# A change to a kernel

A Trainium2 kernel in raw Bass. Each change is traced through the code before it is run; then its result is given, and at the end why.

## The inputs

The reference program's inputs, by name, type and shape:

~~~text
x: float32 [8, 256, 512]
ctx_2048: float32 [8, 256, 512]
L0_xattn_Wq: float32 [512, 512]
L0_xattn_Wk: float32 [128, 512]
L0_xattn_Wv: float32 [128, 512]
L0_xattn_Wfc: float32 [512, 512]
L0_xattn_bfc: float32 [512]
L0_ffn_gate_w: float32 [32, 512]
L0_ffn_Wg: float32 [32, 512, 192]
L0_ffn_Wu: float32 [32, 512, 192]
L0_ffn_Wd: float32 [32, 192, 512]
L0_ffn_cWg: float32 [16, 512, 128]
L0_ffn_cWu: float32 [16, 512, 128]
L0_ffn_cWd: float32 [16, 128, 512]
~~~

## The kernel

This version passes the check below. Parts that the changes do not touch are left out, as marked.

~~~python
from contextlib import ExitStack
import concourse.bass as bass
from concourse import mybir
ALU = mybir.AluOpType
ACT = mybir.ActivationFunctionType
AX = mybir.AxisListType
F32 = mybir.dt.float32
I32 = mybir.dt.int32
U32 = mybir.dt.uint32
BF16 = mybir.dt.bfloat16
F16 = mybir.dt.float16
P = 128
D = 512
C = D // P
NB, S = 8, 256
TT = S // P
NT = NB * TT
H, G, DH = 32, 8, 16
J = H // 2
EPS = 1e-5
DMA = 16
# ... lines 22 to 29 left out
ENTRY = 6
EARLY = ((6,), (7, 8), (9, 10), (11,))
CH = 4
# ... lines 33 to 39 stand in the diff
        sem = lambda n: ctx.enter_context(nc.semaphore(n))
        Wq, Wfc = sb("Wq", [P, C, D], F32), sb("Wfc", [P, C, D], F32)
        Wk, Wv = sb("Wk", [P, C, P], F32), sb("Wv", [P, C, P], F32)
        Bfc = sb("Bfc", [P, D], F32)
        ctxT = [sb(f"ctxT{i}", [P, C, S], F32) for i in range(2)]
        st6 = sb("st6", [P, NT, 6], F32)
        mv = sb("mv", [P, NT, 2], F32)
        eps = sb("eps", [P, 1], F32)
        lnv, root, rstd = sb("lnv", [P, NT], F32), sb("root", [P, NT], F32), sb("rstd", [P, NT], F32)
        fix = sb("fix", [P, 2, NT], F32)
        xn = sb("xn", [P, TT, D], F32)
        xnT = sb("xnT", [P, C, S], F32)
# ... lines 52 to 65 left out
        s1 = [ps(f"s1{i}", [P, TT, S]) for i in range(2)]
        stp = [ps(f"stp{i}", [P, TT, S]) for i in range(STP)]
# ... lines 68 to 73 stand in the diff
        x_loaded = [sem(f"x_loaded{n}") for n in range(len(GROUPS))]
        c_loaded = [sem(f"c_loaded{i}") for i in range(2)]
        ident_ready, vx_ready, kst_ready, mx_clear = sem("ident_ready"), sem("vx_ready"), sem("kst_ready"), sem("mx_clear")
        stats, var_ready, ln_ready, root_ready = sem("stats"), sem("var_ready"), sem("ln_ready"), sem("root_ready")
        fixed, rstd_ready = sem("fixed"), sem("rstd_ready")
        xn_ready, xb_ready = sem("xn_ready"), sem("xb_ready")
        xt_full, qp_full, k_full, v_full, mt_full = (sem(n) for n in ("xt_full", "qp_full", "k_full", "v_full", "mt_full"))
        ot_full, fc_full, ovt_full = sem("ot_full"), sem("fc_full"), sem("ovt_full")
        xt_empty, qp_empty, k_empty, v_empty = sem("xt_empty"), sem("qp_empty"), sem("k_empty"), sem("v_empty")
        mt_step, mt_empty = sem("mt_step"), sem("mt_empty")
        ov_empty, ovt_empty, ot_empty, fc_empty = sem("ov_empty"), sem("ovt_empty"), sem("ot_empty"), sem("fc_empty")
# ... lines 85 to 101 left out
        def head(j, r):
            return (2 * (j % CH) + r) * C + j // CH
        def maxima_of(b, j):
            if b == 0 and j < len(EARLY):
# ... lines 106 to 111 stand in the diff
        xv = x_in.rearrange("(t p) d -> p t d", p=P)
        @block.sync
        def _(sp):
            def load_x(k):
                t0, t1 = GROUPS[k]
                sp.dma_start(xs[:, t0:t1, :], xv[:, t0:t1, :]).then_inc(x_loaded[k], DMA)
            def load_ctx(b):
                sp.dma_start(ctxT[b % 2][:, :, :], ctx_in[b]).then_inc(c_loaded[b % 2], DMA)
            load_x(0)
            load_ctx(0)
            sp.dma_start(Wk[:, :, :], wk).then_inc(wk_loaded, DMA)
            sp.dma_start(Wq[:, :, :], wq).then_inc(wq_loaded, DMA)
            sp.dma_start(Wv[:, :, :], wv).then_inc(wv_loaded, DMA)
# ... lines 125 to 155 left out
            def stack_max(n):
                b, c = n // NC, n % NC
                sp.wait_ge(mt_empty, n + 1)
                for l in range(2):
# ... lines 160 to 165 stand in the diff
            stack_max(0)
            load_x(3)
            for b in range(NB):
                for j in range(0, J, CH):
# ... lines 170 to 182 left out
                    if j == CH and b == 0:
                        sp.dma_start(Bfc[:, :], bfc).then_inc(w_loaded, DMA)
# ... lines 185 to 190 stand in the diff
            pool.wait_ge(ident_ready, 1)
            pool.affine_select(out=ident[:, :], in_=ident[:, :], compare_op=ALU.not_equal, fill=1.0, base=0,
# ... lines 193 to 201 left out
            def add_bias(b):
                for t in range(TT):
                    tile = b * TT + t
                    pool.wait_ge(xn_ready, tile + 1)
                    pool.tensor_tensor(xs[:, tile, :], xs[:, tile, :], Bfc[:, :], ALU.add).then_inc(xb_ready, 1)
# ... lines 207 to 222 left out
            pool.wait_ge(w_loaded, 2 * DMA)
# ... lines 224 to 230 left out
        def _(act):
            def deviations(b):
                ts = slice(b * TT, b * TT + TT)
                act.wait_ge(var_ready, b + 1)
# ... lines 235 to 240 stand in the diff
            def x_evac(b, t):
                act.wait_ge(xt_full, b * TT + t + 1)
                act.copy(xnT[:, :, t * P:(t + 1) * P], turn_cols).then_inc(xt_empty, 1)
            def k_first(b):
# ... lines 245 to 247 left out
                act.copy(k3[b % 2][:, 0, :], turn[:, 0:S]).then_inc(k_hi, 1)
# ... lines 249 to 276 left out
            def exponentials(b, j):
                g = b * G + j // 2
                if j % 2 == 0 and g >= 2:
                    act.wait_ge(av_done, g - 1)
                for r in range(2):
                    n = b * H + 2 * j + r
                    act.wait_ge(st_ready, n + 1)
                    act.activation(pt[g % 2][:, 2 * (j % 2) + r, :, :], stp[n % STP][:, :, :], ACT.Exp,
                                   scale=DH ** -0.5).then_inc(exp_done, 1)
# ... lines 286 to 299 left out
            for b in range(NB):
                for j in range(J):
                    exponentials(b, j)
                    if b == 0 and j == 0:
# ... lines 304 to 309 stand in the diff
                        x_evac(b + 2, 1)
                    if j == 2 and b < NB - 1:
# ... lines 312 to 328 left out
        def _(dve):
# ... lines 330 to 354 left out
            def normalise(b, t):
                tile = b * TT + t
                if tile >= 2:
                    dve.wait_ge(xt_full, tile - 1)
                dve.tensor_scalar(xn[:, t, :], xs[:, tile, :], mv[:, tile, 0:1], rstd[:, tile:tile + 1],
                                  ALU.subtract, ALU.mult).then_inc(xn_ready, 1)
# ... lines 361 to 388 left out
            def split_max(n):
# ... lines 390 to 394 left out
                dve.scalar_tensor_tensor(nm[n % 2][:, 1, :], turn[0:4 * CH, 0:P], -1.0, nm[n % 2][:, 0, :],
                                         ALU.mult, ALU.subtract).then_inc(mt_empty, 1)
            def weigh(b, p):
# ... lines 398 to 402 left out
                dve.reciprocal(rec[pair % 2][:, :, :], v[:, :, DH:DH + 1]).then_inc(rec_done, 1)
                dve.wait_ge(rec_done, pair + 1)
                dst = o[b % 2][:, :, :].rearrange("p t (g c d) -> p t g c d", c=C, d=DH)[:, :, :, p, :]
                dve.tensor_tensor(dst, v[:, :, 0:DH].rearrange("p (t k) d -> p t k d", t=TT),
                                  rec[pair % 2][:, :, :].rearrange("p (t k) d -> p t k d", t=TT)
                                  .broadcast_to([P, TT, 2 * C, DH]), ALU.mult).then_inc(ovt_empty, 1)
            def add_out(b, t):
                tile = b * TT + t
                dve.wait_ge(xb_ready, tile + 1)
# ... lines 412 to 418 stand in the diff
            normalise(0, 1)
            k_split(0)
# ... lines 421 to 439 left out
            for b in range(NB):
                for j in range(J):
# ... lines 442 to 463 left out
                    if j in (11, 12) and b < NB - 3:
                        normalise(b + 3, j - 11)
                    if j == 14 and b < NB - 2:
# ... lines 467 to 472 stand in the diff
            weigh(NB - 1, 3)
            add_out(NB - 1, 0)
            add_out(NB - 1, 1)
        @block.tensor
        def _(pe):
            def transpose_x0(t):
                pe.wait_ge(xn_ready, t + 1)
                for c in range(C):
                    m = pe.transpose(x0_ps[t][:, c * P:(c + 1) * P], xn[:, t, c * P:(c + 1) * P], ident[:, :])
                m.then_inc(xt_full, 1)
            def transpose_x(b, t):
                pe.wait_ge(xn_ready, b * TT + t + 1)
                for c in range(C):
                    m = pe.transpose(turn[:, c * P:(c + 1) * P], xn[:, t, c * P:(c + 1) * P], ident[:, :])
                m.then_inc(xt_full, 1)
# ... lines 488 to 750 left out
            pe.wait_ge(fc_empty, (NB - 1) * TT)
# ... lines 752 to 754 left out
            pe.wait_ge(fc_empty, NB * TT - 1)
            project_out(NB - 1, 1, range(C))
E_, K_ = 32, 4
TILE = P
NS = (NT * P * K_) // TILE + E_
IL, IS = 192, 128
IW = IL + IS
IP = 3 * P
SMALL = 0.05
# ... lines 764 to 797 stand in the diff
        none = sb("none", [P, 1], F32)
# ... lines 799 to 963 stand in the diff
            def done(ins):
# ... lines 965 to 1068 stand in the diff
            done(dve.tensor_tensor(far[:, :], tabf[:, :], empty[:, :], ALU.add))
            done(dve.tensor_scalar(dst[:, :], far[:, :], 1.0, None, ALU.subtract))
def experts(nc, ident, xd, out, tabs, wts, W, w_loaded):
    tok, dst, slot_e, slot_buf, cum_i, turns = tabs
    with ExitStack() as ctx:
        sb = lambda n, s, d: ctx.enter_context(nc.sbuf_tensor(n, s, d))
        ps = lambda n, s: ctx.enter_context(nc.psum_tensor(n, s, F32))
        sem = lambda n: ctx.enter_context(nc.semaphore(n))
        idx = [sb(f"gidx{i}", [P, 1], U32) for i in range(2)]
# ... lines 1078 to 1085 left out
        xt_ps = [ps(f"xt_ps{i}", [P, 512]) for i in range(2)]
# ... lines 1087 to 1091 left out
        xt_full, xt_empty, gu_full = sem("xt_full2"), sem("xt_empty2"), sem("gu_full")
# ... lines 1093 to 1151 left out
            def x_evac(s, p):
                act.wait_ge(xt_full, s + 1)
                act.copy(xT[p][:, :, :], xt_ps[p][:, :].rearrange("p (c t) -> p c t", c=C)).then_inc(xt_empty, 1)
# ... lines 1155 to 1207 left out
        def _(pe):
# ... lines 1209 to 1255 left out
            down(last + 1, 1, pe.value_load(slot_buf[0:1, bass.ds(last + 1, 1)], min_val=0, max_val=NW - 1))
def build(nc, t, out):
    xd = nc.dram_tensor("xd", (NT * P, XW), F32, kind="Internal").ap()
# ... lines 1259 to 1271 stand in the diff
    import concourse.bacc as bacc
    from concourse.bass_utils import run_bass_kernel_spmd
# ... lines 1274 to 1279 left out
        both = lambda n: np.concatenate([a[f"L0_ffn_W{n}"], np.repeat(a[f"L0_ffn_cW{n}"], 2, axis=0)],
                                        axis=1 if n == "d" else 2)
# ... lines 1282 to 1302 left out
~~~

## The check

Each version is built for the chip and then run in the instruction-level simulator with its race detector on. The run must end, and the outputs must be finite and agree with the reference within bounds. A version can fail by a data race, a semaphore race, a deadlock, NaN or inf, wrong values, a read of memory that it has not written, or a refusal by the build. The simulator fills memory that was never written with NaN and refuses most reads of bytes that still belong to an earlier tile.

## Change 1, to the kernel above

~~~diff
--- before.py
+++ after.py
@@ -33,7 +33,7 @@
 NC = J // CH
 STP = 3
 VW = 2 * DH
-def attention(nc, x_in, ctx_in, wq, wk, wv, wfc, bfc, xs, st_new, ident):
+def attention(nc, x_in, ctx_in, wq, wk, wv, wfc, bfc, xs, ident, new, out, xd, kept, xd_stored):
     with ExitStack() as ctx:
         sb = lambda n, s, d: ctx.enter_context(nc.sbuf_tensor(n, s, d))
         ps = lambda n, s: ctx.enter_context(nc.psum_tensor(n, s, F32))
@@ -68,6 +68,11 @@
         ov = ps("ov", [P, 2, S])
         side, turn = ps("side", [P, 512]), ps("turn", [P, 512])
         turn_cols = turn[:, :].rearrange("p (c t) -> p c t", c=C)
+        st_new, mv_new, rstd_new = new
+        ln_new, root_new = sb("ln_new", [P, NT], F32), sb("root_new", [P, NT], F32)
+        fix_new = sb("fix_new", [P, 2, NT], F32)
+        new_stats, new_var, new_ln, new_root = sem("new_stats"), sem("new_var"), sem("new_ln"), sem("new_root")
+        new_fixed, new_rstd, new_normal = sem("new_fixed"), sem("new_rstd"), sem("new_normal")
         w_loaded, passed = sem("a_loaded"), sem("passed")
         wk_loaded, wv_loaded, wq_loaded = sem("wk_loaded"), sem("wv_loaded"), sem("wq_loaded")
         GROUPS = tuple(zip(X_BEGINS, X_BEGINS[1:] + (NT,)))
@@ -106,6 +111,8 @@
                 return [(0, m) for m in EARLY[j]]
             at = b * J + j + LEAD
             return [(at // J, at % J)] if at < NB * J else []
+        def new_tiles(b):
+            return [t for t in (2 * b - 3, 2 * b - 2) if t >= 0]
         def chunk_at(b, j):
             return b * NC + j // CH + 1
         block = ctx.enter_context(nc.Block())
@@ -160,6 +167,12 @@
                     for t in range(TT):
                         dst = qst[b % 2][ROWS_QK + l:ROWS_QK + l + 1, c::C, t * P:(t + 1) * P]
                         sp.dma_start(dst, nm[n % 2][t * G:(t + 1) * G, l, :]).then_inc(m_ready[n % 2], DMA)
+            def keep(tile):
+                sp.wait_ge(fc_empty, tile + 1)
+                sp.dma_start(out[tile * P:(tile + 1) * P, :], xs[:, tile, :]).then_inc(kept[tile % 2], DMA)
+            def store_normal(tile):
+                sp.wait_ge(new_normal, tile + 1)
+                sp.dma_start(xd[tile * P:(tile + 1) * P, 0:D], xs[:, tile, :]).then_inc(xd_stored, DMA)
             stack_k0()
             for c in range(C):
                 stack_q0(c)
@@ -185,6 +198,16 @@
                         sp.dma_start(Wfc[:, :, :], wfc).then_inc(w_loaded, DMA)
                     if j == 2 * CH and b + 4 < NB:
                         load_x(b + 4)
+                    if j == CH and b >= 2:
+                        keep(2 * b - 3)
+                    if j == CH and b >= 3:
+                        store_normal(2 * b - 5)
+                    if j == 2 * CH and b >= 2:
+                        store_normal(2 * b - 4)
+                    if j == 3 * CH and b >= 1:
+                        keep(2 * b - 2)
+            for tile in range(2 * NB - 3, 2 * NB):
+                keep(tile)
         @block.gpsimd
         def _(pool):
             pool.memset(ident[:, :], 0.0).then_inc(ident_ready, 1)
@@ -235,6 +258,12 @@
                 act.activation(lnv[:, ts], mv[:, ts, 1], ACT.Ln, bias=eps[:, :]).then_inc(ln_ready, 1)
                 act.wait_ge(ln_ready, b + 1)
                 act.activation(root[:, ts], lnv[:, ts], ACT.Exp, scale=-0.5).then_inc(root_ready, 1)
+            def new_deviations(b):
+                ts = slice(new_tiles(b)[0], new_tiles(b)[-1] + 1)
+                act.wait_ge(new_var, b)
+                act.activation(ln_new[:, ts], mv_new[:, ts, 1], ACT.Ln, bias=eps[:, :]).then_inc(new_ln, 1)
+                act.wait_ge(new_ln, b)
+                act.activation(root_new[:, ts], ln_new[:, ts], ACT.Exp, scale=-0.5).then_inc(new_root, 1)
             def x0_evac(t):
                 act.wait_ge(xt_full, t + 1)
                 act.copy(xnT[:, :, t * P:(t + 1) * P], x0_ps[t].rearrange("p (c t) -> p c t", c=C)).then_inc(xt_empty, 1)
@@ -304,6 +333,8 @@
                         q_first(1, 1)
                     if j == 0 and b < NB - 2:
                         x_evac(b + 2, 0)
+                    if j == 0 and b >= 2:
+                        new_deviations(b - 1)
                     if j == 1 and b:
                         ov_evac(b - 1, 3)
                     if j == 2 and b < NB - 2:
@@ -412,7 +443,28 @@
                 dve.wait_ge(fc_full, tile + 1)
                 dve.tensor_tensor(xs[:, tile, :], side[:, :], xs[:, tile, :], ALU.add).then_inc(fc_empty, 1)
                 dve.wait_ge(fc_empty, tile + 1)
-                dve.bn_stats(st_new[:, tile, :], xs[:, tile, :])
+                dve.bn_stats(st_new[:, tile, :], xs[:, tile, :]).then_inc(new_stats, 1)
+            def new_moments(b):
+                for t in new_tiles(b):
+                    dve.wait_ge(new_stats, t + 1)
+                    m = dve.bn_aggr(mv_new[:, t, :], st_new[:, t, :])
+                m.then_inc(new_var, 1)
+            def new_refine(b):
+                ts = slice(new_tiles(b)[0], new_tiles(b)[-1] + 1)
+                dve.wait_ge(new_root, b)
+                dve.scalar_tensor_tensor(fix_new[:, 0, ts], mv_new[:, ts, 1], EPS, root_new[:, ts], ALU.add,
+                                         ALU.mult).then_inc(new_fixed, 1)
+                dve.wait_ge(new_fixed, 2 * b - 1)
+                dve.scalar_tensor_tensor(fix_new[:, 1, ts], fix_new[:, 0, ts], -0.5, root_new[:, ts], ALU.mult,
+                                         ALU.mult).then_inc(new_fixed, 1)
+                dve.wait_ge(new_fixed, 2 * b)
+                dve.scalar_tensor_tensor(rstd_new[:, ts], fix_new[:, 1, ts], 1.5, root_new[:, ts], ALU.add,
+                                         ALU.mult).then_inc(new_rstd, 1)
+                dve.wait_ge(new_rstd, b)
+            def new_normalise(tile):
+                dve.wait_ge(kept[tile % 2], (tile // 2 + 1) * DMA)
+                dve.tensor_scalar(xs[:, tile, :], xs[:, tile, :], mv_new[:, tile, 0:1], rstd_new[:, tile:tile + 1],
+                                  ALU.subtract, ALU.mult).then_inc(new_normal, 1)
             moments(0)
             refine(0)
             normalise(0, 0)
@@ -467,6 +519,14 @@
                         q_split(b + 2, 1)
                     if j == 14:
                         weigh(b, 2)
+                    if j == 2 and b >= 2:
+                        new_refine(b - 1)
+                    if j == 2 and b >= 3:
+                        new_normalise(2 * b - 5)
+                    if j == 7 and b >= 2:
+                        new_normalise(2 * b - 4)
+                    if j == 15 and 1 <= b < NB - 1:
+                        new_moments(b)
                     for b1, j1 in maxima_of(b, j):
                         row_max(b1, j1)
             add_out(NB - 2, 1)
@@ -764,34 +824,38 @@
 NW = 4
 GW = C * 2 * IW
 WW = GW + 3 * D
-NX = 4
+LATE = 2 * NB - 5
+GT = 4
+NG = NT // GT
 XW = D + E_
 def load_expert(sp, wts, W, loaded, i, p):
     e = i * NW + p
     sp.dma_start(W[:, p, :], wts[bass.ds(e, 1)].rearrange("e p n -> (e p) n")).then_inc(loaded[p], DMA)
-def route(nc, gate_w, xs, st6, ident, xd, out, tabs, wts, W, w_loaded):
+def route(nc, gate_w, xs, ident, new, xd, out, tabs, wts, W, w_loaded, kept, xd_stored):
     tok, dst, slot_e, slot_buf, cum_i, turns = tabs
     with ExitStack() as ctx:
         sb = lambda n, s, d: ctx.enter_context(nc.sbuf_tensor(n, s, d))
         ps = lambda n, s: ctx.enter_context(nc.psum_tensor(n, s, F32))
         sem = lambda n: ctx.enter_context(nc.semaphore(n))
+        st, mv, rstd = new
         gw = sb("gw", [P, C, E_], F32)
-        mv = sb("r_mv", [P, NT, 2], F32)
-        eps, std, rstd = sb("r_eps", [P, 1], F32), sb("r_std", [P, NT], F32), sb("r_rstd", [P, NT], F32)
-        xn = [sb(f"r_xn{i}", [P, D], F32) for i in range(NX)]
-        xnT = [sb(f"r_xnT{i}", [P, C, P], F32) for i in range(2)]
-        lgT = [sb(f"lgT{i}", [E_, P], F32) for i in range(2)]
+        eps = sb("r_eps", [P, 1], F32)
+        ln, root, fix = sb("r_ln", [P, NT], F32), sb("r_root", [P, NT], F32), sb("r_fix", [P, 2, NT], F32)
+        xl = sb("xl", [P, NT - LATE, D], F32)
+        xnT = [sb(f"r_xnT{i}", [P, C, GT * P], F32) for i in range(2)]
+        parts = [sb(f"parts{i}", [P, GT * P], F32) for i in range(2)]
+        ident4 = sb("ident4", [P, E_], F32)
         lg = sb("lg", [P, NT, E_], F32)
         top, idx = sb("top", [P, NT, 8], F32), sb("idx", [P, NT, 8], U32)
         d4, e4 = sb("d4", [P, NT, K_], F32), sb("e4", [P, NT, K_], F32)
         s4, r4 = sb("s4", [P, NT, 1], F32), sb("r4", [P, NT, 1], F32)
         idf = sb("idf", [P, NT, K_], F32)
         w4 = sb("w4", [P, NT, K_], F32)
-        wx = sb("wx", [P, NT, K_, E_], F32)
-        wa, wb, wrow = (sb(n, [P, NT, E_], F32) for n in ("wa", "wb", "wrow"))
+        wx = sb("wx", [P, GT, K_, E_], F32)
+        wa, wb = sb("wa", [P, GT, E_], F32), sb("wb", [P, GT, E_], F32)
+        wrow = sb("wrow", [P, NT, E_], F32)
         zeros = sb("r_zeros", [P, D], F32)
         iota_e = sb("iota_e", [P, E_], F32)
-        iota_j = sb("iota_j", [P, NT - 1], F32)
         iota_s = sb("iota_s", [P, NS], F32)
         iota_r = sb("iota_r", [P, P], F16)
         iota_q = sb("iota_q", [P, NS], F16)
@@ -799,165 +863,191 @@
         number = sb("number", [P, NT], F32)
         oh = sb("oh", [P, NT, K_, E_], F32)
         pr = sb("pr", [P, NT, K_, E_], F32)
-        m1, m2 = sb("m1", [P, NT, E_], F32), sb("m2", [P, NT, E_], F32)
+        m1, m2 = sb("m1", [P, GT, E_], F32), sb("m2", [P, GT, E_], F32)
         mask = sb("mask", [P, NT, E_], BF16)
         upper = sb("upper", [P, P], BF16)
         ones = sb("ones", [P, P], BF16)
-        cmp_n = sb("cmp_n", [P, E_, NT - 1], F32)
-        n_e = sb("n_e", [P, E_], F32)
+        up, n_tiles = sb("up", [P, E_], I32), sb("n_tiles", [P, E_], I32)
         sl, cum, base, zero = (sb(n, [P, E_], F32) for n in ("sl", "cum", "base", "zero"))
-        pos = sb("pos", [P, NT, E_], F32)
-        destf = sb("destf", [P, NT, K_], F32)
-        qi, ri = sb("qi", [P, NT, K_], I32), sb("ri", [P, NT, K_], I32)
-        qf, rf = sb("qf", [P, NT, K_], F32), sb("rf", [P, NT, K_], F32)
-        desti = sb("desti", [P, NT, K_], I32)
+        placef = sb("placef", [P, NT, K_], F32)
+        place, ri, ji = (sb(n, [P, NT, K_], I32) for n in ("place", "ri", "ji"))
+        rf, jf, bf, qf = (sb(n, [P, NT, K_], F32) for n in ("rf", "jf", "bf", "qf"))
         end_x, end = sb("end_x", [E_, E_], F32), sb("end", [E_, 1], F32)
         past = sb("past", [E_, NS], BF16)
         sef = sb("sef", [P, NS], F32)
-        ohr, rown = ([sb(f"{n}{i}", [P, K_, P], F16) for i in range(2)] for n in ("ohr", "rown"))
-        ohq = [sb(f"ohq{i}", [P, K_, NS], F16) for i in range(2)]
+        rown = sb("rown", [P, NT, K_, P], F16)
+        ohq = sb("ohq", [P, NT, K_, NS], F16)
         more = sb("more", [P, 1], I32)
         tabf, empty, far = sb("tabf", [P, NS], F32), sb("empty", [P, NS], F32), sb("far", [P, NS], F32)
         xt_ps = [ps(f"r_xt{i}", [P, 512]) for i in range(2)]
-        lgT_ps = [ps(f"r_lgT{i}", [P, 512]) for i in range(2)]
+        part_ps = [ps(f"part_ps{i}", [P, GT * P]) for i in range(2)]
         lg_ps = ps("r_lg", [P, NT, E_])
-        pos_ps, cnt_ps, tab_ps = ps("pos_ps", [P, NT, E_]), ps("cnt_ps", [P, 512]), ps("tab_ps", [P, 512])
+        pos_ps, cnt_ps, tab_ps = ps("pos_ps", [P, 512]), ps("cnt_ps", [P, 512]), ps("tab_ps", [P, 512])
         gw_loaded, iotas, tri = sem("gw_loaded"), sem("iotas"), sem("tri")
         step = sem("r_step")
-        var_ready, std_ready = sem("r_var"), sem("r_std_ready")
-        xn_ready, xn_stored = sem("r_xn"), [sem(f"r_stored{i}") for i in range(NX)]
-        zeros_ready, out_ready, w_ready, w_stored = sem("zeros_ready"), sem("out_ready"), sem("w_ready"), sem("w_stored")
-        ohr_ready, rown_ready, ohq_ready = sem("ohr_ready"), sem("rown_ready"), sem("ohq_ready")
+        var_ready, ln_ready, root_ready, late_ready = sem("r_var"), sem("r_ln_ready"), sem("r_root"), sem("late_ready")
+        zeros_ready, zeros_stored, w_ready, w_stored = sem("zeros_ready"), sem("zeros_stored"), sem("w_ready"), sem("w_stored")
+        id4_ready, ohq_ready = sem("id4_ready"), sem("ohq_ready")
         w4_ready, w_step, ends_ready, ends_full = sem("w4_ready"), sem("w_step"), sem("ends_ready"), sem("ends_full")
-        xt_full, xt_empty, lgT_full, lgT_ready, lg_full = (
-            sem("r_xtf"), sem("r_xte"), sem("r_lgtf"), sem("r_lgtr"), sem("r_lgf"))
+        xt_full, xt_empty = sem("r_xtf"), sem("r_xte")
+        part_full, part_ready, lg_full, lg_ready = sem("part_full"), sem("part_ready"), sem("r_lgf"), sem("lg_ready")
         d4_ready, e4_ready = sem("d4_ready"), sem("e4_ready")
-        mask_ready, pos_full, tab_clear, tab_used, tab_full = (sem(n) for n in (
-            "mask_ready", "pos_full", "tab_clear", "tab_used", "tab_full"))
+        mask_ready, pos_full, cnt_full, tab_full = sem("mask_ready"), sem("pos_full"), sem("cnt_full"), sem("tab_full")
         block = ctx.enter_context(nc.Block())
+        def of(g):
+            return slice(g * GT, (g + 1) * GT)
+        def pos_of(g):
+            return (pos_ps, tab_ps)[g % 2][:, 0:GT * E_].rearrange("p (t e) -> p t e", e=E_)
         @block.sync
         def _(sp):
             sp.dma_start(gw[:, :, :], gate_w).then_inc(gw_loaded, DMA)
-            with sp.Fori(0, NT // NX) as i:
-                for p in range(NX):
-                    t = i * NX + p
-                    sp.wait_ge(xn_ready, t + 1)
-                    sp.dma_start(xd[bass.ds(t * P, P), 0:D], xn[p][:, :]).then_inc(xn_stored[p], DMA)
-            sp.dma_start(out[0:NT * P, :].rearrange("(t p) d -> p t d", p=P), xs[:, :, :]).then_inc(out_ready, DMA)
+            load_expert(sp, wts, W, w_loaded, 0, 0)
+            for t in range(LATE, NT):
+                sp.wait_ge(late_ready, t - LATE + 1)
+                sp.dma_start(xd[t * P:(t + 1) * P, 0:D], xl[:, t - LATE, :]).then_inc(xd_stored, DMA)
             sp.wait_ge(zeros_ready, 1)
-            sp.dma_start(out[NT * P:(NT + 1) * P, :], zeros[:, :]).then_inc(out_ready, DMA)
-            for p in range(NW):
+            sp.dma_start(out[NT * P:(NT + 1) * P, :], zeros[:, :]).then_inc(zeros_stored, DMA)
+            for p in range(1, NW):
                 load_expert(sp, wts, W, w_loaded, 0, p)
-            sp.wait_ge(w_ready, 1)
-            sp.dma_start(xd[:, D:D + E_].rearrange("(t p) e -> p t e", p=P), wrow[:, :, :]).then_inc(w_stored, DMA)
-            for p in range(NX):
-                sp.wait_ge(xn_stored[p], DMA * (NT // NX + 1))
+            for p in range(2):
+                sp.wait_ge(kept[p], NT // 2 * DMA)
+            sp.wait_ge(xd_stored, NT * DMA)
+            sp.wait_ge(zeros_stored, DMA)
             sp.wait_ge(w_stored, DMA)
-            sp.wait_ge(out_ready, 2 * DMA)
         @block.gpsimd
         def _(pool):
-            for p in range(NX):
-                pool.sem_inc(xn_stored[p], DMA)
             pool.iota(iota_e[:, :], [[1, E_]], 0, 0, allow_small_or_imprecise_dtypes=True)
-            pool.iota(iota_j[:, :], [[P, NT - 1]], P, 0, allow_small_or_imprecise_dtypes=True)
-            pool.iota(iota_s[:, :], [[1, NS]], 0, 0, allow_small_or_imprecise_dtypes=True)
             pool.iota(iota_r[:, :], [[1, P]], 0, 0, allow_small_or_imprecise_dtypes=True)
-            pool.iota(iota_q[:, :], [[1, NS]], 0, 0, allow_small_or_imprecise_dtypes=True)
-            pool.iota(none[:, :], [[0, 1]], NT * P + 1, 1, allow_small_or_imprecise_dtypes=True)
             pool.iota(number[:, :], [[P, NT]], 1, 1, allow_small_or_imprecise_dtypes=True)
-            pool.memset(zeros[:, :], 0.0).then_inc(zeros_ready, 1)
-            pool.memset(zero[:, :], 0.0)
             pool.memset(ones[:, :], 1.0)
             pool.memset(upper[:, :], 1.0).then_inc(iotas, 1)
             pool.wait_ge(iotas, 1)
             pool.affine_select(out=upper[:, :], in_=upper[:, :], compare_op=ALU.is_gt, fill=0.0, base=0,
                                pattern=[[1, P]], channel_multiplier=-1).then_inc(tri, 1)
-            pool.wait_ge(w4_ready, 1)
-            for k in range(K_):
-                m = pool.tensor_tensor(wx[:, :, k, :], oh[:, :, k, :], w4[:, :, k:k + 1].broadcast_to([P, NT, E_]),
-                                       ALU.mult)
-            m.then_inc(w_step, 1)
-            pool.wait_ge(w_step, 1)
-            pool.tensor_tensor(wa[:, :, :], wx[:, :, 0, :], wx[:, :, 1, :], ALU.add)
-            pool.tensor_tensor(wb[:, :, :], wx[:, :, 2, :], wx[:, :, 3, :], ALU.add).then_inc(w_step, 1)
-            pool.wait_ge(w_step, 2)
-            pool.tensor_tensor(wrow[:, :, :], wa[:, :, :], wb[:, :, :], ALU.add).then_inc(w_ready, 1)
+            pool.memset(zeros[:, :], 0.0).then_inc(zeros_ready, 1)
+            pool.memset(zero[:, :], 0.0)
+            pool.iota(iota_s[:, :], [[1, NS]], 0, 0, allow_small_or_imprecise_dtypes=True)
+            pool.iota(iota_q[:, :], [[1, NS]], 0, 0, allow_small_or_imprecise_dtypes=True)
+            pool.iota(none[:, :], [[0, 1]], NT * P + 1, 1, allow_small_or_imprecise_dtypes=True).then_inc(iotas, 1)
+            for g in range(NG):
+                pool.wait_ge(w4_ready, g + 1)
+                pool.tensor_tensor(wx[:, :, :, :].rearrange("p t k e -> p (t k) e"),
+                                   oh[:, of(g), :, :].rearrange("p t k e -> p (t k) e"),
+                                   w4[:, of(g), :].rearrange("p t k -> p (t k)").unsqueeze(2)
+                                   .broadcast_to([P, GT * K_, E_]), ALU.mult).then_inc(w_step, 1)
+                pool.wait_ge(w_step, 3 * g + 1)
+                pool.tensor_tensor(wa[:, :, :], wx[:, :, 0, :], wx[:, :, 1, :], ALU.add).then_inc(w_step, 1)
+                pool.tensor_tensor(wb[:, :, :], wx[:, :, 2, :], wx[:, :, 3, :], ALU.add).then_inc(w_step, 1)
+                pool.wait_ge(w_step, 3 * g + 3)
+                pool.tensor_tensor(wrow[:, of(g), :], wa[:, :, :], wb[:, :, :], ALU.add).then_inc(w_ready, 1)
+                pool.wait_ge(w_ready, g + 1)
         @block.scalar
         def _(act):
+            def x_evac(t):
+                act.wait_ge(xt_full, t + 1)
+                if t // GT >= 2:
+                    act.wait_ge(part_full, t // GT - 1)
+                act.copy(xnT[t // GT % 2][:, :, t % GT * P:(t % GT + 1) * P],
+                         xt_ps[t % 2][:, :].rearrange("p (c t) -> p c t", c=C)).then_inc(xt_empty, 1)
+            def parts_evac(g):
+                act.wait_ge(part_full, g + 1)
+                if g >= 2:
+                    act.wait_ge(lg_full, g - 1)
+                act.copy(parts[g % 2][:, :], part_ps[g % 2][:, :]).then_inc(part_ready, 1)
+            def lg_evac(g):
+                act.wait_ge(lg_full, g + 1)
+                act.copy(lg[:, of(g), :], lg_ps[:, of(g), :]).then_inc(lg_ready, 1)
+            def exponentials(g):
+                act.wait_ge(d4_ready, g + 1)
+                act.activation(e4[:, of(g), :], d4[:, of(g), :], ACT.Exp).then_inc(e4_ready, 1)
+            act.preload_act_table_set("natural_log_exp_and_others")
+            x_evac(0)
+            x_evac(1)
             act.wait_ge(var_ready, 1)
-            act.activation(std[:, :], mv[:, :, 1], ACT.Sqrt, bias=eps[:, :]).then_inc(std_ready, 1)
-            with act.Fori(0, NT // 2) as i:
-                for p in range(2):
-                    t = i * 2 + p
-                    act.wait_ge(xt_full, t + 1 + NX)
-                    act.copy(xnT[p][:, :, :], xt_ps[p][:, :].rearrange("p (c t) -> p c t", c=C)).then_inc(xt_empty, 1)
-            act.wait_ge(d4_ready, 1)
-            act.activation(e4[:, :, :], d4[:, :, :], ACT.Exp).then_inc(e4_ready, 1)
-            with act.Fori(0, NT // 2) as i:
-                for p in range(2):
-                    t = i * 2 + p
-                    act.wait_ge(tab_used, t + 1)
-                    act.wait_ge(ohr_ready, t + 1)
-                    act.activation(rown[p][:, :, :], ohr[p][:, :, :], ACT.Copy,
-                                   scale=number[:, bass.ds(t, 1)]).then_inc(rown_ready, 1)
+            act.activation(ln[:, LATE:NT], mv[:, LATE:NT, 1], ACT.Ln, bias=eps[:, :]).then_inc(ln_ready, 1)
+            act.wait_ge(ln_ready, 1)
+            act.activation(root[:, LATE:NT], ln[:, LATE:NT], ACT.Exp, scale=-0.5).then_inc(root_ready, 1)
+            for t in range(2, GT + 2):
+                x_evac(t)
+            for g in range(NG - 1):
+                parts_evac(g)
+                x_evac((g + 1) * GT + 2)
+                lg_evac(g)
+                x_evac((g + 1) * GT + 3)
+                if g < NG - 2:
+                    x_evac((g + 2) * GT)
+                    x_evac((g + 2) * GT + 1)
+                exponentials(g)
+            parts_evac(NG - 1)
+            lg_evac(NG - 1)
+            exponentials(NG - 1)
+            act.wait_ge(w_ready, NG)
+            act.dma_start(xd[:, D:D + E_].rearrange("(t p) e -> p t e", p=P), wrow[:, :, :]).then_inc(w_stored, DMA)
         @block.tensor
         def _(pe):
-            pe.sem_inc(xt_full, NX)
-            pe.sem_inc(lg_full, 2)
+            def transpose(t):
+                if t >= LATE:
+                    pe.wait_ge(late_ready, t - LATE + 1)
+                if t >= 2:
+                    pe.wait_ge(xt_empty, t - 1)
+                x = xs[:, t, :] if t < LATE else xl[:, t - LATE, :]
+                for c in range(C):
+                    m = pe.transpose(xt_ps[t % 2][:, c * P:(c + 1) * P], x[:, c * P:(c + 1) * P], ident[:, :])
+                m.then_inc(xt_full, 1)
+            def partial_logits(g):
+                pe.wait_ge(xt_empty, (g + 1) * GT)
+                if g >= 2:
+                    pe.wait_ge(part_ready, g - 1)
+                for c in range(C):
+                    m = pe.matmul(part_ps[g % 2][c * E_:(c + 1) * E_, :], gw[:, c, :], xnT[g % 2][:, c, :],
+                                  start=True, stop=True)
+                m.then_inc(part_full, 1)
+            def sum_logits(g):
+                pe.wait_ge(part_ready, g + 1)
+                for t in range(GT):
+                    m = pe.matmul(lg_ps[:, g * GT + t, :], parts[g % 2][:, t * P:(t + 1) * P], ident4[:, :],
+                                  start=True, stop=True)
+                m.then_inc(lg_full, 1)
+            def places(g):
+                pe.wait_ge(mask_ready, g + 1)
+                t0, t1 = g * GT, (g + 1) * GT
+                for t in range(t0, t1):
+                    m = pe.matmul(cnt_ps[:, 0:E_], ones[:, :], mask[:, t, :], start=(t == 0), stop=(t == NT - 1))
+                if g == NG - 1:
+                    m.then_inc(cnt_full, 1)
+                m = pe.matmul(pos_of(g), upper[:, :], mask[:, t0:t1, :], start=True, stop=True)
+                for t in range(t1 - 1):
+                    first = max(t + 1, t0)
+                    m = pe.matmul(pos_of(g)[:, first - t0:GT, :], ones[:, :],
+                                  mask[:, t:t + 1, :].broadcast_to([P, t1 - first, E_]),
+                                  start=False, stop=True, skip_group_check=True)
+                m.then_inc(pos_full, 1)
             pe.wait_ge(gw_loaded, DMA)
-            def transpose(t, p):
-                pe.wait_ge(xn_ready, t + 1)
-                if not (isinstance(t, int) and t < 2):
-                    pe.wait_ge(xt_empty, t - 1)
-                for c in range(C):
-                    m = pe.transpose(xt_ps[p % 2][:, c * P:(c + 1) * P], xn[p][:, c * P:(c + 1) * P], ident[:, :])
-                m.then_inc(xt_full, 1)
-            def logits(t, p):
-                pe.wait_ge(xt_empty, t + 1)
-                pe.wait_ge(lgT_ready, t + 1)
-                for c in range(C):
-                    m = pe.matmul(lgT_ps[p][0:E_, 0:P], gw[:, c, :], xnT[p][:, c, :], start=(c == 0), stop=(c == C - 1))
-                m.then_inc(lgT_full, 1)
-            def turn_logits(t, p):
-                pe.wait_ge(lgT_ready, t + 3)
-                pe.matmul(lg_ps[:, bass.ds(t, 1), :].rearrange("p a e -> p (a e)"), lgT[p][:, :],
-                          ident[0:E_, 0:E_], start=True, stop=True).then_inc(lg_full, 1)
-            transpose(0, 0)
-            transpose(1, 1)
-            logits(0, 0)
-            with pe.Fori(0, NT // NX - 1) as i:
-                for p in range(NX):
-                    transpose(i * NX + p + 2, (p + 2) % NX)
-                    logits(i * NX + p + 1, (p + 1) % 2)
-                    turn_logits(i * NX + p, p % 2)
-            for t in range(NT - NX, NT):
-                if t + 2 < NT:
-                    transpose(t + 2, (t + 2) % NX)
-                if t + 1 < NT:
-                    logits(t + 1, (t + 1) % 2)
-                turn_logits(t, t % 2)
+            for t in range(GT):
+                transpose(t)
+            pe.wait_ge(id4_ready, 1)
             pe.wait_ge(tri, 1)
-            pe.wait_ge(mask_ready, 1)
-            pe.matmul(pos_ps[:, :, :], upper[:, :], mask[:, :, :], start=True, stop=True)
-            for t in range(NT - 1):
-                m = pe.matmul(pos_ps[:, t + 1:NT, :], ones[:, :],
-                              mask[:, t:t + 1, :].broadcast_to([P, NT - 1 - t, E_]),
-                              start=False, stop=True, skip_group_check=True)
-            for t in range(NT):
-                m = pe.matmul(cnt_ps[:, 0:E_], ones[:, :], mask[:, t, :], start=(t == 0), stop=(t == NT - 1))
-            m.then_inc(pos_full, 1)
+            for g in range(NG - 1):
+                transpose((g + 1) * GT)
+                transpose((g + 1) * GT + 1)
+                partial_logits(g)
+                transpose((g + 1) * GT + 2)
+                sum_logits(g)
+                transpose((g + 1) * GT + 3)
+                if g:
+                    places(g - 1)
+            partial_logits(NG - 1)
+            sum_logits(NG - 1)
+            places(NG - 2)
+            places(NG - 1)
             pe.wait_ge(ends_ready, 1)
             pe.matmul(cnt_ps[:, E_:E_ + NS], ones[0:E_, :], past[:, :], start=True, stop=True).then_inc(ends_full, 1)
-            pe.wait_ge(tab_clear, 1)
-            with pe.Fori(0, NT // 2) as i:
-                for p in range(2):
-                    t = i * 2 + p
-                    pe.wait_ge(rown_ready, t + 1)
-                    pe.wait_ge(ohq_ready, t + 1)
-                    for k in range(K_):
-                        m = pe.matmul(tab_ps[:, 0:NS], rown[p][:, k, :], ohq[p][:, k, :], start=False, stop=True,
-                                      skip_group_check=True)
-                    m.then_inc(tab_used, 1)
+            for t in range(NT):
+                pe.wait_ge(ohq_ready, t + 1)
+                for k in range(K_):
+                    m = pe.matmul(tab_ps[:, 0:NS], rown[:, t, k, :], ohq[:, t, k, :], start=(t == 0 and k == 0),
+                                  stop=(t == NT - 1 and k == K_ - 1))
+            m.then_inc(tab_full, 1)
         @block.vector
         def _(dve):
             made = [0]
@@ -965,104 +1055,102 @@
                 made[0] += 1
                 ins.then_inc(step, 1)
                 dve.wait_ge(step, made[0])
-            dve.sem_inc(tab_used, 2)
-            dve.sem_inc(lgT_ready, 2)
+            def largest(g):
+                ts = range(g * GT, (g + 1) * GT)
+                dve.wait_ge(lg_ready, g + 1)
+                for t in ts:
+                    s = dve.max(top[:, t, :], lg[:, t, :])
+                done(s)
+                for t in ts:
+                    s = dve.max_index(idx[:, t, :], top[:, t, :], lg[:, t, :])
+                done(s)
+                dve.tensor_tensor(d4[:, of(g), :], top[:, of(g), 0:K_], top[:, of(g), 0:1].broadcast_to([P, GT, K_]),
+                                  ALU.subtract).then_inc(d4_ready, 1)
+                done(dve.tensor_copy(idf[:, of(g), :], idx[:, of(g), 0:K_]))
+                done(dve.tensor_tensor(oh[:, of(g), :, :].rearrange("p t k e -> p (t k) e"),
+                                       iota_e[:, :].unsqueeze(1).broadcast_to([P, GT * K_, E_]),
+                                       idf[:, of(g), :].rearrange("p t k -> p (t k)").unsqueeze(2)
+                                       .broadcast_to([P, GT * K_, E_]), ALU.is_equal))
+                dve.tensor_tensor(m1[:, :, :], oh[:, of(g), 0, :], oh[:, of(g), 1, :], ALU.add)
+                done(dve.tensor_tensor(m2[:, :, :], oh[:, of(g), 2, :], oh[:, of(g), 3, :], ALU.add))
+                dve.tensor_tensor(mask[:, of(g), :], m1[:, :, :], m2[:, :, :], ALU.add).then_inc(mask_ready, 1)
+            def weights(g):
+                dve.wait_ge(e4_ready, g + 1)
+                done(dve.tensor_reduce(s4[:, of(g), :], e4[:, of(g), :], AX.X, ALU.add))
+                done(dve.reciprocal(r4[:, of(g), :], s4[:, of(g), :]))
+                dve.tensor_tensor(w4[:, of(g), :], e4[:, of(g), :], r4[:, of(g), :].broadcast_to([P, GT, K_]),
+                                  ALU.mult).then_inc(w4_ready, 1)
+            def rows(g):
+                dve.wait_ge(pos_full, g + 1)
+                for t in range(g * GT, (g + 1) * GT):
+                    s = dve.tensor_tensor(pr[:, t, :, :], oh[:, t, :, :],
+                                          pos_of(g)[:, t - g * GT:t - g * GT + 1, :].broadcast_to([P, K_, E_]), ALU.mult)
+                done(s)
+                done(dve.tensor_reduce(placef[:, of(g), :], pr[:, of(g), :, :], AX.X, ALU.add))
+                done(dve.tensor_copy(place[:, of(g), :], placef[:, of(g), :]))
+                done(dve.tensor_scalar(ri[:, of(g), :], place[:, of(g), :], P - 1, None, ALU.bitwise_and))
+                done(dve.tensor_copy(rf[:, of(g), :], ri[:, of(g), :]))
+                for t in range(g * GT, (g + 1) * GT):
+                    for k in range(K_):
+                        dve.tensor_scalar(rown[:, t, k, :], iota_r[:, :], rf[:, t, k:k + 1], number[:, t:t + 1],
+                                          ALU.is_equal, ALU.mult)
             dve.memset(eps[:, :], EPS)
-            for t in range(NT):
-                s = dve.bn_aggr(mv[:, t, :], st6[:, t, :])
+            for t in range(LATE, NT):
+                s = dve.bn_aggr(mv[:, t, :], st[:, t, :])
             s.then_inc(var_ready, 1)
-            dve.wait_ge(std_ready, 1)
-            done(dve.reciprocal(rstd[:, :], std[:, :]))
-            def normalise(t, p):
-                dve.wait_ge(xt_full, t + 1)
-                dve.wait_ge(xn_stored[p], (t - p) * (DMA // NX) + DMA)
-                dve.tensor_scalar(xn[p][:, :], xs[:, bass.ds(t, 1), :].rearrange("p a d -> p (a d)"),
-                                  mv[:, bass.ds(t, 1), 0], rstd[:, bass.ds(t, 1)], ALU.subtract,
-                                  ALU.mult).then_inc(xn_ready, 1)
-            def logits_evac(t, p):
-                dve.wait_ge(lgT_full, t + 1)
-                dve.wait_ge(lg_full, t + 1)
-                dve.tensor_copy(lgT[p][:, :], lgT_ps[p][0:E_, 0:P]).then_inc(lgT_ready, 1)
-            for p in range(NX - 1):
-                normalise(p, p)
-            with dve.Fori(0, NT // NX - 1) as i:
-                for p in range(NX):
-                    normalise(i * NX + p + NX - 1, (p + NX - 1) % NX)
-                    logits_evac(i * NX + p, p % 2)
-            normalise(NT - 1, NX - 1)
-            for t in range(NT - NX, NT):
-                logits_evac(t, t % 2)
-            dve.wait_ge(lg_full, NT + 2)
-            done(dve.tensor_copy(lg[:, :, :], lg_ps[:, :, :]))
-            for t in range(NT):
-                s = dve.max(top[:, t, :], lg[:, t, :])
-            done(s)
-            for t in range(NT):
-                s = dve.max_index(idx[:, t, :], top[:, t, :], lg[:, t, :])
-            done(s)
-            dve.tensor_tensor(d4[:, :, :], top[:, :, 0:K_], top[:, :, 0:1].broadcast_to([P, NT, K_]),
-                              ALU.subtract).then_inc(d4_ready, 1)
-            done(dve.tensor_copy(idf[:, :, :], idx[:, :, 0:K_]))
-            dve.wait_ge(iotas, 1)
-            ie = iota_e[:, :].unsqueeze(1).broadcast_to([P, NT, E_])
-            for k in range(K_):
-                s = dve.tensor_tensor(oh[:, :, k, :], ie, idf[:, :, k:k + 1].broadcast_to([P, NT, E_]), ALU.is_equal)
-            done(s)
-            dve.tensor_tensor(m1[:, :, :], oh[:, :, 0, :], oh[:, :, 1, :], ALU.add)
-            done(dve.tensor_tensor(m2[:, :, :], oh[:, :, 2, :], oh[:, :, 3, :], ALU.add))
-            dve.tensor_tensor(mask[:, :, :], m1[:, :, :], m2[:, :, :], ALU.add).then_inc(mask_ready, 1)
-            dve.wait_ge(e4_ready, 1)
-            done(dve.tensor_reduce(s4[:, :, :], e4[:, :, :], AX.X, ALU.add))
-            done(dve.reciprocal(r4[:, :, :], s4[:, :, :]))
-            dve.tensor_tensor(w4[:, :, :], e4[:, :, :], r4[:, :, :].broadcast_to([P, NT, K_]),
-                              ALU.mult).then_inc(w4_ready, 1)
-            dve.wait_ge(pos_full, 1)
-            done(dve.tensor_copy(n_e[:, :], cnt_ps[:, 0:E_]))
-            done(dve.tensor_tensor(cmp_n[:, :, :], n_e[:, :].unsqueeze(2).broadcast_to([P, E_, NT - 1]),
-                                   iota_j[:, :].unsqueeze(1).broadcast_to([P, E_, NT - 1]), ALU.is_gt))
-            done(dve.tensor_reduce(sl[:, :], cmp_n[:, :, :], AX.X, ALU.add))
-            done(dve.tensor_scalar(sl[:, :], sl[:, :], 1.0, None, ALU.add))
+            dve.tensor_reduce(ident4[:, :], ident[:, :].rearrange("p (c e) -> p e c", e=E_), AX.X,
+                              ALU.add).then_inc(id4_ready, 1)
+            dve.memset(tok[:, NS:NS + 2], 0)
+            dve.memset(slot_e[:, NS:NS + 2], 0)
+            dve.memset(slot_buf[:, NS:NS + 2], 0)
+            dve.wait_ge(root_ready, 1)
+            late = slice(LATE, NT)
+            done(dve.scalar_tensor_tensor(fix[:, 0, late], mv[:, late, 1], EPS, root[:, late], ALU.add, ALU.mult))
+            done(dve.scalar_tensor_tensor(fix[:, 1, late], fix[:, 0, late], -0.5, root[:, late], ALU.mult, ALU.mult))
+            done(dve.scalar_tensor_tensor(rstd[:, late], fix[:, 1, late], 1.5, root[:, late], ALU.add, ALU.mult))
+            for t in range(LATE, NT):
+                dve.tensor_scalar(xl[:, t - LATE, :], xs[:, t, :], mv[:, t, 0:1], rstd[:, t:t + 1], ALU.subtract,
+                                  ALU.mult).then_inc(late_ready, 1)
+            dve.wait_ge(iotas, 2)
+            largest(0)
+            for g in range(1, NG):
+                largest(g)
+                weights(g - 1)
+                if g < NG - 1:
+                    rows(g - 1)
+            dve.wait_ge(cnt_full, 1)
+            done(dve.tensor_scalar(up[:, :], cnt_ps[:, 0:E_], float(TILE - 1), None, ALU.add))
+            done(dve.tensor_scalar(n_tiles[:, :], up[:, :], TILE.bit_length() - 1, None, ALU.arith_shift_right))
+            done(dve.tensor_scalar(sl[:, :], n_tiles[:, :], 1.0, None, ALU.max))
             done(dve.tensor_tensor_scan(cum[:, :], sl[:, :], zero[:, :], 0.0, ALU.add, ALU.add))
-            done(dve.tensor_tensor(base[:, :], cum[:, :], sl[:, :], ALU.subtract))
+            dve.tensor_tensor(base[:, :], cum[:, :], sl[:, :], ALU.subtract)
             done(dve.tensor_tensor(end_x[:, :], cum[0:E_, :], ident[0:E_, 0:E_], ALU.mult))
             done(dve.tensor_reduce(end[:, :], end_x[:, :], AX.X, ALU.add))
             dve.tensor_scalar(past[:, :], iota_s[0:E_, :], end[:, :], None, ALU.is_ge).then_inc(ends_ready, 1)
-            done(dve.tensor_scalar(base[:, :], base[:, :], float(TILE), None, ALU.mult))
+            weights(NG - 1)
+            rows(NG - 2)
+            rows(NG - 1)
+            for k in range(K_):
+                s = dve.tensor_tensor(pr[:, :, k, :], oh[:, :, k, :], base[:, :].unsqueeze(1).broadcast_to([P, NT, E_]),
+                                      ALU.mult)
+            dve.tensor_scalar(ji[:, :, :], place[:, :, :], 7, None, ALU.arith_shift_right)
+            done(s)
+            done(dve.tensor_reduce(bf[:, :, :], pr[:, :, :, :], AX.X, ALU.add))
+            done(dve.tensor_copy(jf[:, :, :], ji[:, :, :]))
+            done(dve.tensor_tensor(qf[:, :, :], bf[:, :, :], jf[:, :, :], ALU.add))
+            for t in range(NT):
+                for k in range(K_):
+                    s = dve.tensor_scalar(ohq[:, t, k, :], iota_q[:, :], qf[:, t, k:k + 1], None, ALU.is_equal)
+                s.then_inc(ohq_ready, 1)
             done(dve.tensor_copy(cum_i[:, :], cum[:, :]))
             done(dve.tensor_scalar(more[:, :], cum_i[:, E_ - 1:E_], 1, None, ALU.add))
             done(dve.tensor_scalar(turns[:, 0:1], more[:, :], 1, None, ALU.arith_shift_right))
             dve.tensor_scalar(turns[:, 1:2], turns[:, 0:1], 2, 2, ALU.mult, ALU.subtract)
-            dve.memset(tok[:, NS:NS + 2], 0)
-            dve.memset(slot_e[:, NS:NS + 2], 0)
-            dve.memset(slot_buf[:, NS:NS + 2], 0)
-            done(dve.tensor_tensor(pos[:, :, :], pos_ps[:, :, :], base[:, :].unsqueeze(1).broadcast_to([P, NT, E_]),
-                                   ALU.add))
-            for k in range(K_):
-                s = dve.tensor_tensor(pr[:, :, k, :], oh[:, :, k, :], pos[:, :, :], ALU.mult)
-            done(s)
-            done(dve.tensor_reduce(destf[:, :, :], pr[:, :, :, :], AX.X, ALU.add))
-            done(dve.tensor_copy(desti[:, :, :], destf[:, :, :]))
-            dve.tensor_scalar(qi[:, :, :], desti[:, :, :], 7, None, ALU.arith_shift_right)
-            done(dve.tensor_scalar(ri[:, :, :], desti[:, :, :], P - 1, None, ALU.bitwise_and))
-            dve.tensor_copy(qf[:, :, :], qi[:, :, :])
-            dve.memset(tab_ps[:, 0:NS], 0.0).then_inc(tab_clear, 1)
-            done(dve.tensor_copy(rf[:, :, :], ri[:, :, :]))
-            with dve.Fori(0, NT // 2) as i:
-                for p in range(2):
-                    t = i * 2 + p
-                    dve.wait_ge(tab_used, t + 1)
-                    r = rf[:, bass.ds(t, 1), :].rearrange("p a k -> p (a k)").unsqueeze(2).broadcast_to([P, K_, P])
-                    dve.tensor_tensor(ohr[p][:, :, :], iota_r[:, :].unsqueeze(1).broadcast_to([P, K_, P]), r,
-                                      ALU.is_equal).then_inc(ohr_ready, 1)
-                    q = qf[:, bass.ds(t, 1), :].rearrange("p a k -> p (a k)").unsqueeze(2).broadcast_to([P, K_, NS])
-                    dve.tensor_tensor(ohq[p][:, :, :], iota_q[:, :].unsqueeze(1).broadcast_to([P, K_, NS]), q,
-                                      ALU.is_equal).then_inc(ohq_ready, 1)
             dve.wait_ge(ends_full, 1)
-            done(dve.tensor_copy(sef[:, :], cnt_ps[:, E_:E_ + NS]))
-            done(dve.tensor_scalar(sef[:, :], sef[:, :], float(E_ - 1), None, ALU.min))
+            done(dve.tensor_scalar(sef[:, :], cnt_ps[:, E_:E_ + NS], float(E_ - 1), None, ALU.min))
             done(dve.tensor_copy(slot_e[:, 0:NS], sef[:, :]))
             dve.tensor_scalar(slot_buf[:, 0:NS], slot_e[:, 0:NS], NW - 1, None, ALU.bitwise_and)
-            dve.wait_ge(tab_used, NT + 2)
+            dve.wait_ge(tab_full, 1)
             done(dve.tensor_copy(tabf[:, :], tab_ps[:, 0:NS]))
             done(dve.tensor_scalar(empty[:, :], tabf[:, :], 0.0, none[:, :], ALU.is_equal, ALU.mult))
             dve.tensor_scalar(tok[:, 0:NS], tabf[:, :], 1.0, 1.0, ALU.max, ALU.subtract)
@@ -1259,13 +1347,16 @@
     with ExitStack() as ctx:
         sb = lambda n, s, d: ctx.enter_context(nc.sbuf_tensor(n, s, d))
         xs, ident = sb("xs", [P, NT, D], F32), sb("ident", [P, P], F32)
-        st_new = sb("st_new", [P, NT, 6], F32)
+        new = (sb("st_new", [P, NT, 6], F32), sb("mv_new", [P, NT, 2], F32), sb("rstd_new", [P, NT], F32))
+        kept = [ctx.enter_context(nc.semaphore(f"kept{i}")) for i in range(2)]
+        xd_stored = ctx.enter_context(nc.semaphore("xd_stored"))
         tabs = (sb("tok", [P, NS + 2], U32), sb("dst", [P, NS], U32), sb("slot_e", [P, NS + 2], I32),
                 sb("slot_buf", [P, NS + 2], I32), sb("cum_i", [P, E_], I32), sb("turns", [P, 2], I32))
         w_loaded = [ctx.enter_context(nc.semaphore(f"w_loaded{i}")) for i in range(NW)]
-        attention(nc, t["x"], t["ctx"], t["wq"], t["wk"], t["wv"], t["wfc"], t["bfc"], xs, st_new, ident)
+        attention(nc, t["x"], t["ctx"], t["wq"], t["wk"], t["wv"], t["wfc"], t["bfc"], xs, ident, new, out, xd, kept,
+                  xd_stored)
         W = sb("W", [P, NW, WW], F32)
-        route(nc, t["gate_w"], xs, st_new, ident, xd, out, tabs, t["wts"], W, w_loaded)
+        route(nc, t["gate_w"], xs, ident, new, xd, out, tabs, t["wts"], W, w_loaded, kept, xd_stored)
         experts(nc, ident, xd, out, tabs, t["wts"], W, w_loaded)
 def kernel(**inputs):
     import numpy as np
~~~

### Trace

1. Hunks in order.
- Attention signature: takes `new`, `out`, `xd`, `kept`, `xd_stored`. It adds SBUF `ln_new`, `root_new`, `fix_new` and seven semaphores.
- `new_tiles(b)`: tiles 2b-3 and 2b-2.
- SP: `keep` (xs to out) and `store_normal` (xs to xd).
- ACT: `new_deviations`.
- DVE: `new_stats` increments, `new_moments`, `new_refine`, `new_normalise` (in place in xs).
- Route: tiles 0..10 come from xs and 11..15 from `xl`. Logits go in groups of GT=4 through `part_ps` and `ident4`. `pos_of(g)` alternates `pos_ps`/`tab_ps`. Destinations are split into place and base, and rown/ohq are whole arrays.
- Build: wider `new`, `kept[2]`, `xd_stored`.

2. Is every tile below 11 covered? `new_moments(b)` runs for b=1..6: tile [0], then [1,2], up to [9,10]. `new_deviations(b-1)` at j=0 and `new_refine(b-1)` at j=2, for b=2..7, take the same tiles. `new_normalise` runs 0 at b=2 j=7, 1 at b=3 j=2, 2 at b=3 j=7, and finally 9 and 10 at b=7. `new_normal` rises in tile order, and each `store_normal(tile)` waits tile+1. `new_fixed` goes 2b-1, 2b within call b. Each scale is refined before it is used. LATE = 11 matches.

3. Counts. keep takes odd tiles 1..11 (b=2..7), even tiles 0..12 (b=1..7), then 13, 14, 15: eight per parity, and `NT // 2 * DMA` = 128. xd gets 11 early stores plus 5 late ones, which is `NT * DMA`. Both final waits need the full totals, so no partial mixture can meet them.

4. Can two DMAs on `kept[p]` blur the wait in `new_normalise`? Tile 9 waits `kept[1]` >= 80, and keep(11) adds to the same semaphore. The Trainium skill's DMA page on the increment of 16 warns that a second DMA in flight can fill the count of the first. keep(11) waits `fc_empty` >= 12, made by add_out(5,1). If that call follows DVE's j=2 work at b=7, the wait for tile 9 precedes it. If it comes earlier, nothing printed orders them. The even side is alike: keep(2) needs add_out(1,0), against new_normalise(0) at b=2 j=7. The add_out calls in the loop are left out. SP placing keep(2b-3) at j=4 and keep(2b-2) at j=12 is compatible with additions near j=3 and j=8..11, but does not prove them. This stays a possible C.

5. In-place overwrite: the full `kept` count for that tile says the read of xs has landed, and `new_moments` has waited for the `new_stats` of the `bn_stats` that read it. Route does not write xs, so late keep DMAs may still read it. W reuses only attention's freed space, and xs is allocated outside.

6. PSUM in route: xt 2, part 2 (512 fp32 = 2048 B each), lg 1, pos, cnt, tab: 8 banks. `partial_logits` writes 32 partitions per c at 0, 32, 64, 96, M=32, N=512. `start=True` clears only the written quadrant, so four parts share a bank safely. `ident4[p,e]` is 1 where p%32 == e, so `sum_logits` adds the four parts. Shapes: lhsT [128,128], rhs [128,32].

7. lg_ps is one bank for all groups. Can sum_logits(1) write while ACT reads group 0? It waits `part_ready` 2, from parts_evac(1), which follows lg_evac(0) in ACT's strict FIFO. Ordered, likewise for g=2 and 3.

8. xnT slot 0 is reused by x_evac(8), which waits `part_full` 1; slot 1 by x_evac(12), which waits 2. part_ps reuse at g=2 waits `part_ready` 1. parts reuse waits `lg_full` g-1. Transpose t waits `xt_empty` t-1.

9. Hang test. PE does transposes 0..3, 4, 5, partial(0), 6, sum(0), 7. ACT evacuates 0, 1, does Ln/Exp (DVE gives `var_ready` before it waits for root), evacuates 2..5, parts(0), 6, lg(0), 7, 8, 9, exponentials(0). The last needs largest(0), which needs only `lg_ready` 1. In the middle, sum(1) needs parts(1) after exponentials(0); transpose(11) needs `late_ready` 1, given before largest(0). places(0) needs mask 1, and rows(0) then lets largest(2) run. At the end sum(3) needs exponentials(2), hence largest(2), hence places(0), already issued. exponentials(3) needs largest(3), after rows(1), served by places(1). places(3) needs mask 4. No cycle.

10. pos banks: places(2) rewrites `pos_ps` after mask_ready 3, from largest(2), which DVE runs after rows(0). places(3) rewrites `tab_ps` after largest(3), which follows rows(1). The table matmul starts with `ohq_ready` 1, after rows(3). Its `start=True` clears the bank's `has_written` bits, so the first matmul overwrites where the memset used to zero. `cnt_ps` accumulates in its own bank with `start` only at t=0; the ends matmul reaches it only after DVE read the counts.

11. Arithmetic of places. For g=1, t=0..3 add to all four columns and t=4..6 to later ones, so each tile gets its predecessors. Slots: (n+127)>>7, at least 1, equals the old comparison count. Old destination base*128+pos gives q = base + (pos>>7), r = pos & 127, as now. Number reaches 2048, exact in F16. `done(s)` placed after the `ji` write still waits on the last `pr` write, and the next `done` covers `ji`.

12. Pool: w_step rises by 3 per group; waits 3g+1 and 3g+3 put a semaphore between dependent ops, as the Trainium skill's GPSIMD page demands. `w_ready` g+1 guards wa/wb. `none`, `zero`, iota_s and iota_q precede `iotas` 2, which DVE awaits; `ones` and `upper` are behind `tri`. Each DVE `tensor_tensor` has at most one PSUM input, and Pool has none.

13. Space in route: W 65536, xs 32768, xnT 16384, rown 16384, ohq 12288, xl 10240, oh and pr 16384, with the rest near 20 KiB: about 190 KB, under the limit. Attention grows by under 1 KiB; its total is hidden.

14. Names: `sb("r_root")` and `sem("r_root")` share a string. Whether the builder keeps separate names for tensors and semaphores is not shown, and no printed line says it refuses. `preload_act_table_set` likewise cannot be checked in the printed lines.

15. SP now blocks on `fc_empty` and `new_normal` inside its loop. Both come from DVE work a few j earlier or from the previous b; the exact lead of the stack loads is hidden. A cycle is unlikely.

16. Weighing: no printed line gives a certain fault. The riskiest access is the in-place write of xs[tile] after the DMA to out, closed by `dve.wait_ge(kept[tile % 2], (tile // 2 + 1) * DMA)` provided that `keep` of tile+2 follows it. That placement is the main doubt, the shared name the second. The forecast is a pass.

Verdict before the run: it passes the check (chance of passing: 70 in 100).

### Result

The version passed the check. It also gave the right result on a Trainium2 chip.

## Why change 1 passed

A near version failed with a data race:

~~~text
PsumBankConflict: PSUM bank conflict (core 0): PE WRITE(pos_ps) and the earlier DVE READ(pos_ps) both use PSUM bank 5, partitions 0-31, and nothing orders them: the earlier instruction is DVE instruction #636 and engine PE is only synchronized with DVE instructions through #629.
Prior Instruction I-6281 : DVE TensorTensor out=[dt.float32@pr_set+384:[[2048, 128], [1, 128]]] in=[dt.float32@oh_set+384:[[2048, 128], [1, 128]], dt.float32@pos_ps_set+96:[[512, 128], [0, 4], [1, 32]]] op=AluOpType.mult  update:S[r_step]++1
[cut]
~~~

From that version to this one:

~~~diff
--- before.py
+++ after.py
@@ -883,5 +883,5 @@
         part_ps = [ps(f"part_ps{i}", [P, GT * P]) for i in range(2)]
         lg_ps = ps("r_lg", [P, NT, E_])
-        pos_ps, cnt_ps, tab_ps = ps("pos_ps", [P, NT, E_]), ps("cnt_ps", [P, 512]), ps("tab_ps", [P, 512])
+        pos_ps, cnt_ps, tab_ps = ps("pos_ps", [P, 512]), ps("cnt_ps", [P, 512]), ps("tab_ps", [P, 512])
         gw_loaded, iotas, tri = sem("gw_loaded"), sem("iotas"), sem("tri")
         step = sem("r_step")
@@ -897,4 +897,6 @@
         def of(g):
             return slice(g * GT, (g + 1) * GT)
+        def pos_of(g):
+            return (pos_ps, tab_ps)[g % 2][:, 0:GT * E_].rearrange("p (t e) -> p t e", e=E_)
         @block.sync
         def _(sp):
@@ -1014,8 +1016,8 @@
                 if g == NG - 1:
                     m.then_inc(cnt_full, 1)
-                m = pe.matmul(pos_ps[:, t0:t1, :], upper[:, :], mask[:, t0:t1, :], start=True, stop=True)
+                m = pe.matmul(pos_of(g), upper[:, :], mask[:, t0:t1, :], start=True, stop=True)
                 for t in range(t1 - 1):
                     first = max(t + 1, t0)
-                    m = pe.matmul(pos_ps[:, first:t1, :], ones[:, :],
+                    m = pe.matmul(pos_of(g)[:, first - t0:GT, :], ones[:, :],
                                   mask[:, t:t + 1, :].broadcast_to([P, t1 - first, E_]),
                                   start=False, stop=True, skip_group_check=True)
@@ -1083,5 +1085,5 @@
                 for t in range(g * GT, (g + 1) * GT):
                     s = dve.tensor_tensor(pr[:, t, :, :], oh[:, t, :, :],
-                                          pos_ps[:, t:t + 1, :].broadcast_to([P, K_, E_]), ALU.mult)
+                                          pos_of(g)[:, t - g * GT:t - g * GT + 1, :].broadcast_to([P, K_, E_]), ALU.mult)
                 done(s)
                 done(dve.tensor_reduce(placef[:, of(g), :], pr[:, of(g), :, :], AX.X, ALU.add))
~~~

The weakest point is the bank that `places(g)` writes while DVE still reads an earlier group's positions. PE waits only `mask_ready` g+1, and DVE runs `largest(1)` before `rows(0)`. So `places(1)` can start before `rows(0)` has read. The line `return (pos_ps, tab_ps)[g % 2][:, 0:GT * E_]...` sends group 1 to the other bank. Group 2 returns to `pos_ps` only after `mask_ready` 3, which `largest(2)` gives after the `done(s)` of `rows(0)`. Group 3 returns to `tab_ps` after `mask_ready` 4, from `largest(3)`, which follows `rows(1)`. The table matmuls wait `ohq_ready`, raised after `rows(3)`.

The near version kept all groups in one `pos_ps`, whose 16 * 32 fp32 already fill one 2 KiB bank. Its message names the DVE read `pos_ps_set+96` with output `pr_set+384`. Those offsets are tile 3, the last read of `rows(0)`, so the PE write is that of `places(1)`: `rows(0)` itself waits for `places(0)`, and the later groups wait for `mask_ready` 3 or more, given after this read. Different columns do not help. The message counts the conflict by bank and partitions, and the Trainium skill's PSUM page says a PE write and a DVE read at disjoint columns of one bank and quadrant still collide.

The trace in hindsight. The forecast was right. Step 10 decided it: it ties each reuse of `pos_ps` and `tab_ps` to the earlier `rows`.

Step 4 is false in "The even side is alike": SP issues `store_normal(2 * b - 4)`, which waits for `new_normal`, before `keep(2 * b - 2)`, so the wait in `new_normalise` is already met. Only the odd side rests on left-out lines, the calls of `stack_max` and `split_max`, not on `add_out`.

Step 9 is false in "needs only `lg_ready` 1": DVE must also pass `root_ready` 1 and `iotas` 2 before `largest(0)`; neither closes a cycle.

Step 12 overstates its source in "as the Trainium skill's GPSIMD page demands": the page asks for the wait where a Pool instruction reads partitions that a different core wrote, and these elementwise operations keep every core on its own partitions. The waits are there.

Step 13 is low in "the rest near 20 KiB": the remaining printed tensors add up to about 26 KiB, so the total is near 197 KB, still under the limit.

Steps 4 and 15 rested on left-out lines. The pass settles the doubt over `kept`, the shared string `r_root` and the table preload as far as the check sees, and the chip gave the right result.

To carry over. When a whole-batch PSUM result is split into groups, check that the producer's wait for each group also follows the consumer's read of the last group in that bank. With two alternating banks, check it against the group two back.
